# Re-planned interleaving of projections, output rows, layer norm and weighted sums across the 64 units of a sample, with per-row-tile x loads and stores

A Trainium2 kernel in raw Bass, reviewed for correctness before it was run.

## The reference

~~~python
import numpy as np
import jax
import jax.numpy as jnp
def _softmax(x, axis=-1):
    return jax.nn.softmax(x, axis=axis)
def _gelu(x):
    return jax.nn.gelu(x, approximate=True)
def _silu(x):
    return jax.nn.silu(x)
def _sigmoid(x):
    return jax.nn.sigmoid(x)
def _layernorm(x, axis=-1, eps=1e-05):
    m = jnp.mean(x, axis=axis, keepdims=True)
    v = jnp.var(x, axis=axis, keepdims=True)
    return (x - m) / jnp.sqrt(v + eps)
def _scatter_add(tgt, idx, src, axis=0):
    return tgt.at[idx].add(src)
def _segment_sum(src, seg, n):
    return jax.ops.segment_sum(src, seg, n)
kernel_name = 'mk_adj_preln_d1_adj_r2_1c4a02'
def setup_inputs(seed: int=0):
    np.random.seed(seed)
    _w = jnp.asarray
    def _rec_inputs():
        import jax
        import jax.numpy as jnp
        _gk = jax.random.key(seed)
        x = 7.22e-05 + 1 * jax.random.normal(jax.random.fold_in(_gk, 1), (16, 512, 512), jnp.float32)
        _a = jax.random.bernoulli(jax.random.fold_in(_gk, 2), 0.03125, (16, 512, 512))
        _a = jnp.logical_or(_a, jnp.swapaxes(_a, -1, -2))
        _a = jnp.logical_or(_a, jnp.eye(512, dtype=bool))
        _af = _a.astype(jnp.float32)
        _af = _af * jax.random.uniform(jax.random.fold_in(_gk, 3), (16, 512, 512), jnp.float32, 0.05, 4.42607)
        adj = _af
        return (x, adj)
    x, adj = _rec_inputs()
    def _L0_gnn_setup():
        import jax, jax.numpy as jnp
        import numpy as np
        NUM_HEADS = 16
        key = jax.random.key(seed)
        ks = jax.random.split(key, 7)
        B, N, D = (16, 256, 512)
        return {'x': jax.random.normal(ks[0], (B, N, D), dtype=jnp.float32), 'spatial_encoding': jax.random.normal(ks[1], (B, N, N), dtype=jnp.float32), 'edge_encoding': jax.random.normal(ks[2], (B, N, N), dtype=jnp.float32), 'Wq': jax.random.normal(ks[3], (D, D), dtype=jnp.float32) * D ** (-0.5), 'Wk': jax.random.normal(ks[4], (D, D), dtype=jnp.float32) * D ** (-0.5), 'Wv': jax.random.normal(ks[5], (D, D), dtype=jnp.float32) * D ** (-0.5), 'Wo': jax.random.normal(ks[6], (D, D), dtype=jnp.float32) * D ** (-0.5)}
    _L0_gnn_all = _L0_gnn_setup()
    _L0_gnn_in = {k: v for k, v in _L0_gnn_all.items() if k in ('Wq', 'Wk', 'Wv', 'Wo')}
    del _L0_gnn_all
    return {'x': x, 'adj': adj, 'L0_gnn_Wq': _L0_gnn_in['Wq'], 'L0_gnn_Wk': _L0_gnn_in['Wk'], 'L0_gnn_Wv': _L0_gnn_in['Wv'], 'L0_gnn_Wo': _L0_gnn_in['Wo']}
def reference(x, adj, L0_gnn_Wq, L0_gnn_Wk, L0_gnn_Wv, L0_gnn_Wo):
    import jax
    import jax.numpy as jnp
    def _L0_gnn_ref(x, spatial_encoding, edge_encoding, Wq, Wk, Wv, Wo):
        import jax, jax.numpy as jnp
        import numpy as np
        NUM_HEADS = 16
        B, N, D = x.shape
        H = NUM_HEADS
        hd = D // H
        scale = D ** (-0.5)
        def split_heads(t):
            return t.reshape(B, N, H, hd).transpose(0, 2, 1, 3)
        q = split_heads(x @ Wq.T)
        k = split_heads(x @ Wk.T)
        v = split_heads(x @ Wv.T)
        bias = (spatial_encoding + edge_encoding)[:, None]
        a = jnp.einsum('bhnd,bhmd->bhnm', q, k) * scale + bias
        row_nonzero = jnp.any(a != 0, axis=-1, keepdims=True)
        a = jnp.where(row_nonzero, a, -jnp.inf)
        p = jax.nn.softmax(a, axis=-1)
        p = jnp.where(jnp.isnan(p), 0.0, p)
        o = jnp.einsum('bhnm,bhmd->bhnd', p, v)
        o = o.transpose(0, 2, 1, 3).reshape(B, N, D)
        return o @ Wo.T
    h = jnp.maximum(_layernorm(x, axis=-1), 0.0)
    x = x + _L0_gnn_ref(h, adj, adj, L0_gnn_Wq, L0_gnn_Wk, L0_gnn_Wv, L0_gnn_Wo)
    return x
_drawn_inputs = setup_inputs
def setup_inputs(seed=0):
    import zlib
    import numpy as np
    out = dict(_drawn_inputs(seed))
    spreads = {}
    factors = {'L0_gnn_Wq': 3.249, 'L0_gnn_Wk': 3.203}
    for name, (base, spread) in spreads.items():
        noise = np.random.default_rng([zlib.crc32(name.encode()), seed]).standard_normal(out[name].shape)
        drawn = base * np.exp(spread * noise) if base else spread * noise
        out[name] = jnp.asarray(drawn.astype(out[name].dtype))
    for name, factor in factors.items():
        out[name] = (out[name] * factor).astype(out[name].dtype)
    return out
~~~

## The kernel before

This version passed the check below.

~~~python
from contextlib import ExitStack
import concourse.bass as bass
from concourse import mybir
ALU = mybir.AluOpType
ACT = mybir.ActivationFunctionType
F32 = mybir.dt.float32
F32R = mybir.dt.float32r
P = 128
HEADS = 16
EPS = 1e-5
LAG = 3
RING = 4
GROUPS_PER_CHUNK = 4
def graph_attention(nc, x, adj, wq_t, wk_t, wv_t, wo_t, out):
    B, N, D = x.shape
    HD = D // HEADS
    NT = N // P
    KT = D // P
    PER = P // HD
    CHUNKS = HEADS // PER
    UNITS = HEADS * NT
    CU = UNITS // CHUNKS
    GROUPS = UNITS // PER
    PAIRS = GROUPS // 2
    HALF_SCALE = 0.5 * float(D) ** -0.5
    STACK_DMAS = 3 * PER
    assert (N, D, HD, NT, KT, PER, CHUNKS, CU) == (512, 512, 32, 4, 4, 4, 4, 16)
    with ExitStack() as ctx:
        def sb(name, shape, dt=F32):
            return ctx.enter_context(nc.sbuf_tensor(name, shape, dt))
        def ps(name, shape):
            return ctx.enter_context(nc.psum_tensor(name, shape, F32))
        def sem(name):
            return ctx.enter_context(nc.semaphore(name))
        w_hi = {k: sb(f"w{k}_hi", [P, KT, D], F32R) for k in "qkvo"}
        w_lo = {k: sb(f"w{k}_lo", [P, KT, D], F32R) for k in "qkvo"}
        qk_stack = [sb(f"qk_stack{i}", [3 * HD, 2, PER, N], F32R) for i in range(2)]
        q_stack = [stack[:, 0] for stack in qk_stack]
        k_stack = [stack[:, 1] for stack in qk_stack]
        qk_parts = sb("qk_parts", [P, 4, N], F32R)
        q_lo, q_hi, k_hi, k_lo = (qk_parts[:, i, :] for i in range(4))
        hT_hi = sb("hT_hi", [P, KT, N], F32R)
        hT_lo = sb("hT_lo", [P, KT, N], F32R)
        rows = sb("rows", [P, NT, D])
        adj_sb = sb("adj_sb", [P, NT, N])
        v_sb = sb("v_sb", [P, NT, D])
        v_side = sb("v_side", [P, NT, P])
        ring = sb("ring", [P, RING, N])
        pT = sb("pT", [P, 4, PER, N])
        oT = sb("oT", [P, N])
        oT_hi = sb("oT_hi", [P, CHUNKS, N], F32R)
        oT_lo = sb("oT_lo", [P, CHUNKS, N], F32R)
        ident = sb("ident", [P, P])
        stats = sb("stats", [P, NT, 6])
        mean_var = sb("mean_var", [P, NT, 2])
        var_eps = sb("var_eps", [P, NT])
        rstd = sb("rstd", [P, NT])
        shift = sb("shift", [P, NT])
        consts = sb("consts", [P, 3, NT])
        neg_max = sb("neg_max", [P, UNITS])
        row_sum = sb("row_sum", [P, UNITS])
        r_small = sb("r_small", [P, 4, CU])
        shared = sb("shared", [P, N])
        r_row = shared[:, :].rearrange("p (u d) -> p u d", d=HD)
        hT_full = shared
        stage = pT
        s_ps = ps("s_ps", [P, 2, N])
        t_ps = ps("t_ps", [P, 2, N])
        o_ps = ps("o_ps", [P, N])
        proj_ps = ps("proj_ps", [P, 2, N])
        r_ps = ps("r_ps", [P, N])
        ident_ready = sem("ident_ready")
        consts_ready = sem("consts_ready")
        w_in = [sem(f"w_in{i}") for i in range(4)]
        w_hi_done = sem("w_hi_done")
        w_lo_done = sem("w_lo_done")
        x_in = sem("x_in")
        adj_in = [sem(f"adj_in{nt}") for nt in range(NT)]
        stats_done = sem("stats_done")
        aggr_done = sem("aggr_done")
        rstd_done = sem("rstd_done")
        h_done = sem("h_done")
        hT_made = sem("hT_made")
        hT_hi_done = sem("hT_hi_done")
        hT_full_done = sem("hT_full_done")
        hT_lo_done = sem("hT_lo_done")
        q_made = sem("q_made")
        k_made = sem("k_made")
        q_hi_done = sem("q_hi_done")
        k_hi_done = sem("k_hi_done")
        q_lo_done = sem("q_lo_done")
        k_lo_done = sem("k_lo_done")
        stack_in = sem("stack_in")
        v_made = sem("v_made")
        v_copied = sem("v_copied")
        v_moved = sem("v_moved")
        scores = sem("scores")
        neg_a = sem("neg_a")
        probs = sem("probs")
        probs_T = sem("probs_T")
        pT_copied = sem("pT_copied")
        pv = sem("pv")
        r_step = sem("r_step")
        r_done = sem("r_done")
        r_T = sem("r_T")
        r_copied = sem("r_copied")
        oT_done = sem("oT_done")
        oT_hi_done = sem("oT_hi_done")
        oT_lo_done = sem("oT_lo_done")
        o_made = sem("o_made")
        out_done = sem("out_done")
        resid_in = sem("resid_in")
        stored = sem("stored")
        x_t = x.rearrange("b (t p) d -> b p t d", p=P)
        adj_t = adj.rearrange("b (t p) m -> b p t m", p=P)
        out_t = out.rearrange("b (t p) d -> b p t d", p=P)
        def f(ap):
            return ap.bitcast(F32)
        def unit(u):
            c, rest = divmod(u % UNITS, CU)
            nt, j = divmod(rest, PER)
            return c, nt, j
        def samples(eng, body):
            body(0, first=True)
            with eng.Fori(1, B - 1) as b:
                body(b)
            body(B - 1, last=True)
            body(B, drain=True)
        block = ctx.enter_context(nc.Block())
        @block.sync
        def _(sp):
            def load_x(b):
                sp.dma_start(rows[:, :, :], x_t[b]).then_inc(x_in, 16)
            def load_adj(b, nt):
                if not (isinstance(b, int) and b == 0):
                    sp.wait_ge(neg_a, b * UNITS + ((nt + 1) * PER - CU))
                sp.dma_start(adj_sb[:, nt, :], adj_t[b][:, nt, :]).then_inc(adj_in[nt], 16)
            def fill_stack(b, c):
                n = b * CHUNKS + (c + 1)
                sp.wait_ge(q_lo_done, n)
                sp.wait_ge(k_lo_done, n)
                for row, parts in enumerate((slice(1, 3), slice(0, 3, 2), slice(1, 4, 2))):
                    for j in range(PER):
                        sp.dma_start(f(qk_stack[c % 2][row * HD:(row + 1) * HD, :, j, :]),
                                     f(qk_parts[j * HD:(j + 1) * HD, parts, :])).then_inc(stack_in, 16)
            def body(b, first=False, last=False, drain=False):
                if not first:
                    if not drain:
                        sp.wait_ge(hT_made, b * KT + KT)
                    sp.dma_start(rows[:, :, :], x_t[b - 1]).then_inc(resid_in, 16)
                if not drain:
                    fill_stack(b, 1)
                if not first:
                    for nt in range(NT):
                        sp.wait_ge(out_done, b * NT + (nt + 1 - NT))
                        sp.dma_start(out_t[b - 1][:, nt, :], rows[:, nt, :]).then_inc(stored, 16)
                if not last and not drain:
                    if first:
                        sp.wait_ge(hT_made, b * KT + KT)
                    else:
                        sp.wait_ge(stored, b * (16 * NT))
                    load_x(b + 1)
                if not drain:
                    fill_stack(b, 2)
                    fill_stack(b, 3)
                if not last and not drain:
                    load_adj(b + 1, 0)
                    load_adj(b + 1, 1)
                    fill_stack(b + 1, 0)
                    load_adj(b + 1, 2)
                    load_adj(b + 1, 3)
            load_x(0)
            for n, w in enumerate((wq_t, wk_t, wv_t, wo_t)):
                sp.dma_start(stage[:, n], w.rearrange("(t p) n -> p t n", p=P)).then_inc(w_in[n], 16)
            for nt in range(NT):
                load_adj(0, nt)
            fill_stack(0, 0)
            samples(sp, body)
            sp.wait_ge(stored, B * NT * 16)
        @block.tensor
        def _(pe):
            def split_product(out_ps, pairs, part, parts):
                steps = [(l, r) for lhs, rhs in pairs for l, r in ((lhs[0], rhs[0]), (lhs[1], rhs[0]), (lhs[0], rhs[1]))]
                share = len(steps) // parts
                for i in range(part * share, (part + 1) * share):
                    mm = nc.tensor.matmul(out_ps, steps[i][0], steps[i][1], start=(i == 0), stop=(i == len(steps) - 1))
                return mm if part == parts - 1 else None
            def qk(b, c, which, part):
                bank = "qk".index(which)
                if part == 0:
                    pe.wait_ge(hT_lo_done, b * KT + KT)
                    if c > 1:
                        pe.wait_ge((q_lo_done, k_lo_done)[bank], b * CHUNKS + c)
                    if c == 0:
                        pe.wait_ge(hT_full_done, b * KT + (KT - 1 + bank))
                    if c == 1:
                        pe.wait_ge(v_copied, b * (2 * NT) + 2 * (NT - 1 + bank))
                    if c == 2 and not (isinstance(b, int) and b == 0):
                        pe.wait_ge(out_done, b * NT + (bank - 1))
                cols = slice(c * P, (c + 1) * P)
                mm = split_product(proj_ps[:, bank, :],
                                   [((w_hi[which][:, k, cols], w_lo[which][:, k, cols]), (hT_hi[:, k, :], hT_lo[:, k, :]))
                                    for k in range(KT)], part, 4)
                if mm:
                    mm.then_inc((q_made, k_made)[bank], 1)
            def v_rows(b, nt, part):
                if part == 0:
                    if nt < 2:
                        pe.wait_ge((q_lo_done, k_lo_done)[nt], b * CHUNKS + 1)
                    else:
                        pe.wait_ge(v_copied, b * (2 * NT) + 2 * (nt - 1))
                rows = slice(nt * P, (nt + 1) * P)
                mm = split_product(proj_ps[:, nt % 2, :],
                                   [((hT_hi[:, k, rows], hT_lo[:, k, rows]), (w_hi["v"][:, k, :], w_lo["v"][:, k, :]))
                                    for k in range(KT)], part, 2)
                if mm:
                    mm.then_inc(v_made, 1)
            def o_rows(b, nt, part):
                if part == 0:
                    if nt == 0:
                        pe.wait_ge(oT_lo_done, b * CHUNKS + CHUNKS)
                    if nt < 2:
                        if not (isinstance(b, int) and b == B - 1):
                            pe.wait_ge((q_lo_done, k_lo_done)[nt], b * CHUNKS + (CHUNKS + 2))
                    else:
                        pe.wait_ge(out_done, b * NT + (nt - 1))
                rows = slice(nt * P, (nt + 1) * P)
                mm = split_product(proj_ps[:, nt % 2, :],
                                   [((oT_hi[:, k, rows], oT_lo[:, k, rows]), (w_hi["o"][:, k, :], w_lo["o"][:, k, :]))
                                    for k in range(KT)], part, 2)
                if mm:
                    mm.then_inc(o_made, 1)
            def transpose_h(b, k):
                if k == 0:
                    pe.wait_ge(h_done, b * NT + NT)
                if k < 2:
                    if not (isinstance(b, int) and b == 0):
                        pe.wait_ge((q_lo_done, k_lo_done)[k], b * CHUNKS)
                else:
                    pe.wait_ge(hT_full_done, b * KT + (k - 1))
                for nt in range(NT):
                    mm = nc.tensor.transpose(proj_ps[:, k % 2, nt * P:(nt + 1) * P], rows[:, nt, k * P:(k + 1) * P],
                                             ident[:, :])
                mm.then_inc(hT_made, 1)
            def make_scores(b, u):
                c, nt, j = unit(u)
                if u % CU == 0:
                    pe.wait_ge(stack_in, b * (CHUNKS * STACK_DMAS * 16) + (u // CU + 1) * STACK_DMAS * 16)
                if not (isinstance(b, int) and b * UNITS + u < 2):
                    pe.wait_ge(neg_a, b * UNITS + (u - 1))
                nc.tensor.matmul(s_ps[:, u % 2, :], q_stack[c % 2][:, j, nt * P:(nt + 1) * P], k_stack[c % 2][:, j, :],
                                 start=True, stop=True).then_inc(scores, 1)
            def transpose_probs(b, u):
                pe.wait_ge(probs, b * UNITS + (u + 1))
                if not (isinstance(b, int) and b * UNITS + u < 2):
                    pe.wait_ge(pT_copied, b * UNITS + (u - 1))
                for m in range(NT):
                    mm = nc.tensor.transpose(t_ps[:, u % 2, m * P:(m + 1) * P], ring[:, u % RING, m * P:(m + 1) * P],
                                             ident[:, :])
                mm.then_inc(probs_T, 1)
            def spread_r(b, c):
                pe.wait_ge(r_done, b * CHUNKS + (c + 1))
                if not (isinstance(b, int) and b == 0 and c == 0):
                    pe.wait_ge(r_copied, b * CHUNKS + c)
                for nt in range(NT):
                    mm = nc.tensor.transpose(r_ps[:, nt * P:(nt + 1) * P],
                                             r_row[:, nt * PER:(nt + 1) * PER, :].rearrange("p j d -> p (j d)"),
                                             ident[:, :])
                mm.then_inc(r_T, 1)
            def weigh_v(b, p):
                c, half = divmod(p % PAIRS, 2)
                pe.wait_ge(pT_copied, b * UNITS + (p + 1) * 2 * PER)
                if half == 0 and not (isinstance(b, int) and b == 0 and p == 0):
                    pe.wait_ge(oT_done, b * CHUNKS + c)
                if c == CHUNKS - 1 and half == 0:
                    pe.wait_ge(v_moved, b + 1)
                g = 2 * p % 4
                for m in range(NT):
                    for j in range(PER):
                        h = c * PER + j
                        mm = nc.tensor.matmul(o_ps[j * HD:(j + 1) * HD, half * 2 * P:(half + 1) * 2 * P],
                                              v_sb[:, m, h * HD:(h + 1) * HD], pT[:, g:g + 2, j, m * P:(m + 1) * P],
                                              start=(m == 0), stop=(m == NT - 1), skip_group_check=True)
                mm.then_inc(pv, 1)
            def body(b, first=False, last=False, drain=False):
                for u in range(UNITS if not drain else CU):
                    c, t = divmod(u, CU)
                    if not drain and not (last and u == UNITS - 1):
                        make_scores(b, u + 1)
                    if not (first and u < LAG) and not (drain and u >= LAG):
                        transpose_probs(b, u - LAG)
                    if t < 8 and not drain and not (last and c == CHUNKS - 1):
                        nb, ncx = (b, c + 1) if c < CHUNKS - 1 else (b + 1, 0)
                        qk(nb, ncx, "qk"[t // 4], t % 4)
                    if t >= 8 and c == 0 and not first:
                        o_rows(b - 1, (t - 8) // 2, t % 2)
                    if t >= 8 and t % 2 == 0 and c == 2 and not last:
                        transpose_h(b + 1, (t - 8) // 2)
                    if t >= 8 and c == 3 and not last:
                        v_rows(b + 1, (t - 8) // 2, t % 2)
                    if u % 8 == 4 and not (first and u < 12) and not (drain and u > 4):
                        weigh_v(b, (u - 12) // 8)
                    if t == 5 and not (first and c == 0):
                        spread_r(b if c else b - 1, (c - 1) % CHUNKS)
            pe.wait_ge(ident_ready, 2)
            for k in range(KT):
                transpose_h(0, k)
            pe.wait_ge(w_lo_done, 2)
            for which in "qk":
                for part in range(4):
                    qk(0, 0, which, part)
            pe.wait_ge(w_lo_done, 4)
            for nt in range(NT):
                for part in range(2):
                    v_rows(0, nt, part)
            make_scores(0, 0)
            samples(pe, body)
        @block.vector
        def _(dve):
            def split_w(n):
                k = "qkvo"[n]
                dve.wait_ge(w_hi_done, n + 1)
                nc.vector.tensor_tensor(w_lo[k][:, :, :], stage[:, n], f(w_hi[k][:, :, :]),
                                        ALU.subtract).then_inc(w_lo_done, 1)
            def copy_pT(b, u):
                c, nt, j = unit(u)
                g = u // PER
                dve.wait_ge(probs_T, b * UNITS + (u + 1))
                if j == 0 and not (isinstance(b, int) and b * GROUPS + g < 4):
                    dve.wait_ge(pv, b * PAIRS + (g - 2) // 2)
                nc.vector.tensor_copy(pT[:, g % 4, j, :], t_ps[:, u % 2, :]).then_inc(pT_copied, 1)
            def add_adj_and_max(b, u, wait):
                if wait:
                    dve.wait_ge(scores, b * UNITS + (u + 1))
                nc.vector.tensor_tensor_reduce(ring[:, u % RING, :], s_ps[:, u % 2, :], adj_sb[:, unit(u)[1], :], -2.0, 3e38,
                                               ALU.add, ALU.min, neg_max[:, u:u + 1]).then_inc(neg_a, 1)
            def row_stats(b, nt):
                if nt == 0:
                    dve.wait_ge(x_in, b * 16 + 16)
                nc.vector.bn_stats(stats[:, nt, :], rows[:, nt, :]).then_inc(stats_done, 1)
            def aggregate(b):
                if isinstance(b, int):
                    dve.wait_ge(stats_done, b * NT + NT)
                for nt in range(NT):
                    nc.vector.bn_aggr(mean_var[:, nt, :], stats[:, nt, :]).then_inc(aggr_done, 1)
            def split_q(b, c):
                dve.wait_ge(q_hi_done, b * CHUNKS + (c + 1))
                nc.vector.scalar_tensor_tensor(out=q_lo, in0=proj_ps[:, 0, :], scalar=HALF_SCALE, in1=f(q_hi),
                                               op0=ALU.mult, op1=ALU.subtract).then_inc(q_lo_done, 1)
            def split_k(b, c):
                dve.wait_ge(k_hi_done, b * CHUNKS + (c + 1))
                nc.vector.tensor_tensor(k_lo, proj_ps[:, 1, :], f(k_hi), ALU.subtract).then_inc(k_lo_done, 1)
            def invert_sums(b, c):
                cols = slice(c * CU, (c + 1) * CU)
                n = b * (4 * CHUNKS) + 4 * c
                dve.wait_ge(probs, b * UNITS + (c + 1) * CU)
                if not (isinstance(b, int) and b == 0 and c == 0):
                    dve.wait_ge(r_done, b * CHUNKS + c)
                nc.vector.reciprocal(r_small[:, 0, :], row_sum[:, cols]).then_inc(r_step, 1)
                nc.vector.tensor_scalar(r_small[:, 1, :], neg_max[:, cols], 0.0, None, ALU.is_equal).then_inc(r_step, 1)
                dve.wait_ge(r_step, n + 2)
                nc.vector.scalar_tensor_tensor(out=r_small[:, 2, :], in0=row_sum[:, cols], scalar=float(N),
                                               in1=r_small[:, 1, :], op0=ALU.is_equal, op1=ALU.mult).then_inc(r_step, 1)
                dve.wait_ge(r_step, n + 3)
                nc.vector.tensor_scalar(r_small[:, 3, :], r_small[:, 2, :], 0.0, None, ALU.is_equal).then_inc(r_step, 1)
            def normalise_o(b, c):
                dve.wait_ge(r_copied, b * CHUNKS + (c + 1))
                dve.wait_ge(pv, b * PAIRS + (c + 1) * 2)
                nc.vector.tensor_tensor(oT[:, :], o_ps[:, :], oT[:, :], ALU.mult).then_inc(oT_done, 1)
            def move_v(b):
                dve.wait_ge(v_copied, (b + 1) * (2 * NT))
                if not (isinstance(b, int) and b == 0):
                    dve.wait_ge(pv, b * PAIRS)
                nc.vector.tensor_copy(v_sb[:, :, (CHUNKS - 1) * P:D], v_side[:, :, :]).then_inc(v_moved, 1)
            def add_residual(b, nt):
                if nt == 0:
                    dve.wait_ge(resid_in, b * 16 + 16)
                dve.wait_ge(o_made, b * NT + (nt + 1))
                nc.vector.tensor_tensor(rows[:, nt, :], proj_ps[:, nt % 2, :], rows[:, nt, :],
                                        ALU.add).then_inc(out_done, 1)
            def body(b, first=False, last=False, drain=False):
                for u in range(UNITS if not drain else CU + 1):
                    c, t = divmod(u, CU)
                    if not drain:
                        add_adj_and_max(b, u, first and u <= LAG)
                    if c == 1 and t == 14 and not last and not drain:
                        dve.wait_ge(stats_done, b * NT + 2 * NT)
                    if not last and u in (UNITS - 1,):
                        dve.wait_ge(adj_in[0], b * 16 + 32)
                    if not first and not drain and u in (PER - 1, 2 * PER - 1, 3 * PER - 1):
                        dve.wait_ge(adj_in[(u + 1) // PER], b * 16 + 16)
                    if not (first and u < LAG) and not (drain and u >= LAG):
                        copy_pT(b, u - LAG)
                    if t == 2 and not (first and c == 0) and not (drain and c):
                        invert_sums(b if c else b - 1, (c - 1) % CHUNKS)
                    if t == 6 and not (first and c == 0):
                        normalise_o(b if c else b - 1, (c - 1) % CHUNKS)
                    if t in (5, 8) and not drain and not (last and c == CHUNKS - 1):
                        nb, ncx = (b, c + 1) if c < CHUNKS - 1 else (b + 1, 0)
                        (split_q if t == 5 else split_k)(nb, ncx)
                    if c == 0 and t == 7 and not drain:
                        move_v(b)
                    if not first and u in (10, 12, 14, 16):
                        add_residual(b - 1, (u - 10) // 2)
                    if c == 1 and not last and not drain:
                        if t in (10, 11, 12, 13):
                            row_stats(b + 1, t - 10)
                        if t == 14:
                            aggregate(b + 1)
            for nt in range(NT):
                row_stats(0, nt)
            aggregate(0)
            split_w(0)
            split_w(1)
            split_q(0, 0)
            split_k(0, 0)
            split_w(2)
            split_w(3)
            for nt in range(NT):
                dve.wait_ge(adj_in[nt], 16)
            samples(dve, body)
        @block.scalar
        def _(act):
            def round_w(n):
                act.wait_ge(w_in[n], 16)
                nc.scalar.activation(w_hi["qkvo"[n]][:, :, :], stage[:, n], ACT.Copy).then_inc(w_hi_done, 1)
            def exponentials(b, u):
                act.wait_ge(neg_a, b * UNITS + (u + 1))
                nc.scalar.activation(ring[:, u % RING, :], ring[:, u % RING, :], ACT.Exp, bias=neg_max[:, u:u + 1],
                                     scale=-1.0, accum_out=row_sum[:, u:u + 1]).then_inc(probs, 1)
            def normalise(b, nt):
                act.wait_ge(rstd_done, b * 4 + 4)
                nc.scalar.activation(rows[:, nt, :], rows[:, nt, :], ACT.Identity, bias=shift[:, nt:nt + 1],
                                     scale=rstd[:, nt:nt + 1]).then_inc(h_done, 1)
            def round_hT(b, k):
                act.wait_ge(hT_made, b * KT + (k + 1))
                if k == 0 and not (isinstance(b, int) and b == 0):
                    act.wait_ge(k_made, b * CHUNKS)
                nc.scalar.activation(hT_hi[:, k, :], proj_ps[:, k % 2, :], ACT.Relu).then_inc(hT_hi_done, 1)
                if k:
                    act.wait_ge(hT_lo_done, b * KT + k)
                elif not (isinstance(b, int) and b == 0):
                    act.wait_ge(r_T, b * CHUNKS - 2)
                nc.scalar.activation(hT_full[:, :], proj_ps[:, k % 2, :], ACT.Relu).then_inc(hT_full_done, 1)
            def round_q(b, c):
                act.wait_ge(q_made, b * CHUNKS + (c + 1))
                if not (isinstance(b, int) and b == 0 and c == 0):
                    act.wait_ge(stack_in, b * (CHUNKS * STACK_DMAS * 16) + c * STACK_DMAS * 16)
                nc.scalar.activation(q_hi, proj_ps[:, 0, :], ACT.Copy, scale=HALF_SCALE).then_inc(q_hi_done, 1)
            def round_k(b, c):
                act.wait_ge(k_made, b * CHUNKS + (c + 1))
                nc.scalar.activation(k_hi, proj_ps[:, 1, :], ACT.Copy).then_inc(k_hi_done, 1)
            def copy_v(b, nt):
                act.wait_ge(v_made, b * NT + (nt + 1))
                if nt == 0 and not (isinstance(b, int) and b == 0):
                    act.wait_ge(pv, b * PAIRS - 2)
                    act.wait_ge(v_moved, b)
                cut = (CHUNKS - 1) * P
                nc.scalar.activation(v_sb[:, nt, 0:cut], proj_ps[:, nt % 2, 0:cut], ACT.Copy).then_inc(v_copied, 1)
                nc.scalar.activation(v_side[:, nt, :], proj_ps[:, nt % 2, cut:D], ACT.Copy).then_inc(v_copied, 1)
            def copy_r(b, c):
                act.wait_ge(r_T, b * CHUNKS + (c + 1))
                if not (isinstance(b, int) and b == 0 and c == 0):
                    act.wait_ge(oT_lo_done, b * CHUNKS + c)
                nc.scalar.activation(oT[:, :], r_ps[:, :], ACT.Copy).then_inc(r_copied, 1)
            def round_o(b, c):
                act.wait_ge(oT_done, b * CHUNKS + (c + 1))
                if c == 0 and not (isinstance(b, int) and b == 0):
                    act.wait_ge(o_made, b * NT)
                nc.scalar.activation(oT_hi[:, c, :], oT[:, :], ACT.Copy).then_inc(oT_hi_done, 1)
            def body(b, first=False, last=False, drain=False):
                for u in range(UNITS if not drain else CU):
                    c, t = divmod(u, CU)
                    if not drain:
                        exponentials(b, u)
                    if t == 5 and not (first and c == 0):
                        copy_r(b if c else b - 1, (c - 1) % CHUNKS)
                    if t in (4, 7) and not drain and not (last and c == CHUNKS - 1):
                        nb, ncx = (b, c + 1) if c < CHUNKS - 1 else (b + 1, 0)
                        (round_q if t == 4 else round_k)(nb, ncx)
                    if t == 8 and not (first and c == 0):
                        round_o(b if c else b - 1, (c - 1) % CHUNKS)
                    if not last and not drain:
                        if c == 2 and t in (1, 2, 3, 5):
                            normalise(b + 1, (1, 2, 3, 5).index(t))
                        if c == 2 and t in (8, 10, 12, 14):
                            round_hT(b + 1, (t - 8) // 2)
                        if c == 3 and t in (9, 11, 13, 15):
                            copy_v(b + 1, (t - 9) // 2)
            for nt in range(NT):
                normalise(0, nt)
            round_w(0)
            round_w(1)
            for k in range(KT):
                round_hT(0, k)
            round_q(0, 0)
            round_k(0, 0)
            round_w(2)
            round_w(3)
            for nt in range(NT):
                copy_v(0, nt)
            samples(act, body)
        @block.gpsimd
        def _(pool):
            nc.gpsimd.memset(ident[:, :], 0.0).then_inc(ident_ready, 1)
            nc.gpsimd.memset(consts[:, 0, :], EPS).then_inc(consts_ready, 1)
            nc.gpsimd.memset(consts[:, 1, :], -0.5).then_inc(consts_ready, 1)
            nc.gpsimd.memset(consts[:, 2, :], -1.0).then_inc(consts_ready, 1)
            pool.wait_ge(ident_ready, 1)
            nc.gpsimd.affine_select(out=ident[:, :], in_=ident[:, :], compare_op=ALU.not_equal, fill=1.0, base=0,
                                    pattern=[[-1, P]], channel_multiplier=1).then_inc(ident_ready, 1)
            def inverse_deviation(b):
                pool.wait_ge(aggr_done, b * NT + NT)
                nc.gpsimd.tensor_tensor(var_eps[:, :], mean_var[:, :, 1], consts[:, 0, :], ALU.add).then_inc(rstd_done, 1)
                pool.wait_ge(rstd_done, b * 4 + 1)
                nc.gpsimd.tensor_tensor(rstd[:, :], var_eps[:, :], consts[:, 1, :], ALU.pow).then_inc(rstd_done, 1)
                pool.wait_ge(rstd_done, b * 4 + 2)
                nc.gpsimd.tensor_tensor(var_eps[:, :], rstd[:, :], consts[:, 2, :], ALU.mult).then_inc(rstd_done, 1)
                pool.wait_ge(rstd_done, b * 4 + 3)
                nc.gpsimd.tensor_tensor(shift[:, :], mean_var[:, :, 0], var_eps[:, :], ALU.mult).then_inc(rstd_done, 1)
            def split_hT(b, k):
                pool.wait_ge(hT_full_done, b * KT + (k + 1))
                nc.gpsimd.tensor_tensor(hT_lo[:, k, :], hT_full[:, :], f(hT_hi[:, k, :]), ALU.subtract).then_inc(hT_lo_done, 1)
            def repeat_r(b, c):
                pool.wait_ge(r_step, b * (4 * CHUNKS) + 4 * (c + 1))
                if not (isinstance(b, int) and b == 0 and c == 0):
                    pool.wait_ge(r_T, b * CHUNKS + c)
                nc.gpsimd.tensor_tensor(r_row[:, :, :], r_small[:, 0, :].unsqueeze(2).to_broadcast([P, CU, HD]),
                                        r_small[:, 3, :].unsqueeze(2).to_broadcast([P, CU, HD]),
                                        ALU.mult).then_inc(r_done, 1)
            def split_o(b, c):
                pool.wait_ge(oT_hi_done, b * CHUNKS + (c + 1))
                nc.gpsimd.tensor_tensor(oT_lo[:, c, :], oT[:, :], f(oT_hi[:, c, :]), ALU.subtract).then_inc(oT_lo_done, 1)
            def body(b, first=False, last=False, drain=False):
                for c in range(CHUNKS if not drain else 1):
                    if not (first and c == 0):
                        repeat_r(b if c else b - 1, (c - 1) % CHUNKS)
                        split_o(b if c else b - 1, (c - 1) % CHUNKS)
                    if c == 1 and not last and not drain:
                        inverse_deviation(b + 1)
                    if c == 2 and not last and not drain:
                        for k in range(KT):
                            split_hT(b + 1, k)
            pool.wait_ge(consts_ready, 3)
            inverse_deviation(0)
            for k in range(KT):
                split_hT(0, k)
            samples(pool, body)
_INS = ["x", "adj", "wq_t", "wk_t", "wv_t", "wo_t"]
def kernel(x, adj, L0_gnn_Wq, L0_gnn_Wk, L0_gnn_Wv, L0_gnn_Wo):
    import numpy as np
    import concourse.bacc as bacc
    from concourse import mybir as mb
    from concourse.bass_utils import run_bass_kernel_spmd
    given = dict(zip(_INS, (x, adj, *(np.asarray(w).T for w in (L0_gnn_Wq, L0_gnn_Wk, L0_gnn_Wv, L0_gnn_Wo)))))
    nc = bacc.Bacc("TRN2", target_bir_lowering=False, num_devices=1)
    arrays, args = {}, []
    for name in _INS:
        a = np.ascontiguousarray(given[name])
        arrays[f"in_{name}"] = a
        args.append(nc.dram_tensor(f"in_{name}", a.shape, mb.dt.from_np(a.dtype), kind="ExternalInput").ap())
    shape = tuple(np.asarray(x).shape)
    args.append(nc.dram_tensor("out_0", shape, mb.dt.from_np(np.dtype("float32")), kind="ExternalOutput").ap())
    graph_attention(nc, *args)
    r = run_bass_kernel_spmd(nc, [arrays], core_ids=[0])
    return r.results[0]["out_0"]
~~~

## The change

The change spreads the side work (Q/K/V and output projections, layer norm, transposes, P·V) more evenly over the 64 score units of a sample. Explicit slot tables `QK_PLAN`, `O_PLAN`, `STATS_SLOT`, `NORMALISE_SLOT`, `HT_SLOT` and `V_SLOT` replace the modular arithmetic on `t`. x loads and output stores get one semaphore per row tile, `weigh_v` is split over two units, and the h and o products wait only for the K-tiles that each part reads. The last V copy moves into the next sample, and the pool engine splits the first h tile earlier.

~~~diff
--- before.py
+++ after.py
@@ -9,9 +9,15 @@
 HEADS = 16
 EPS = 1e-5
 LAG = 3
 RING = 4
-GROUPS_PER_CHUNK = 4
+QK_PLAN = {(1, "q"): (0, 4, 3), (1, "k"): (4, 4, 7), (2, "q"): (19, 3, 21), (2, "k"): (22, 3, 24),
+           (3, "q"): (25, 4, 32), (3, "k"): (32, 4, 35), (0, "q"): (41, 3, 43), (0, "k"): (44, 4, 47)}
+O_PLAN = ((8, 3), (11, 3), (14, 2), (16, 3))
+STATS_SLOT = 26
+NORMALISE_SLOT = 32
+HT_SLOT = 37
+V_SLOT, V_SLOTS = 48, 4
 def graph_attention(nc, x, adj, wq_t, wk_t, wv_t, wo_t, out):
     B, N, D = x.shape
     HD = D // HEADS
     NT = N // P
@@ -73,9 +79,9 @@
         consts_ready = sem("consts_ready")
         w_in = [sem(f"w_in{i}") for i in range(4)]
         w_hi_done = sem("w_hi_done")
         w_lo_done = sem("w_lo_done")
-        x_in = sem("x_in")
+        x_in = [sem(f"x_in{nt}") for nt in range(NT)]
         adj_in = [sem(f"adj_in{nt}") for nt in range(NT)]
         stats_done = sem("stats_done")
         aggr_done = sem("aggr_done")
         rstd_done = sem("rstd_done")
@@ -109,9 +115,9 @@
         oT_lo_done = sem("oT_lo_done")
         o_made = sem("o_made")
         out_done = sem("out_done")
         resid_in = sem("resid_in")
-        stored = sem("stored")
+        stored = [sem(f"stored{nt}") for nt in range(NT)]
         x_t = x.rearrange("b (t p) d -> b p t d", p=P)
         adj_t = adj.rearrange("b (t p) m -> b p t m", p=P)
         out_t = out.rearrange("b (t p) d -> b p t d", p=P)
         def f(ap):
@@ -128,10 +134,10 @@
             body(B, drain=True)
         block = ctx.enter_context(nc.Block())
         @block.sync
         def _(sp):
-            def load_x(b):
-                sp.dma_start(rows[:, :, :], x_t[b]).then_inc(x_in, 16)
+            def load_x(b, nt):
+                sp.dma_start(rows[:, nt, :], x_t[b][:, nt, :]).then_inc(x_in[nt], 16)
             def load_adj(b, nt):
                 if not (isinstance(b, int) and b == 0):
                     sp.wait_ge(neg_a, b * UNITS + ((nt + 1) * PER - CU))
                 sp.dma_start(adj_sb[:, nt, :], adj_t[b][:, nt, :]).then_inc(adj_in[nt], 16)
@@ -152,83 +158,85 @@
                     fill_stack(b, 1)
                 if not first:
                     for nt in range(NT):
                         sp.wait_ge(out_done, b * NT + (nt + 1 - NT))
-                        sp.dma_start(out_t[b - 1][:, nt, :], rows[:, nt, :]).then_inc(stored, 16)
+                        sp.dma_start(out_t[b - 1][:, nt, :], rows[:, nt, :]).then_inc(stored[nt], 16)
                 if not last and not drain:
-                    if first:
-                        sp.wait_ge(hT_made, b * KT + KT)
-                    else:
-                        sp.wait_ge(stored, b * (16 * NT))
-                    load_x(b + 1)
+                    for nt in range(NT):
+                        if not first:
+                            sp.wait_ge(stored[nt], b * 16)
+                        elif nt == 0:
+                            sp.wait_ge(hT_made, b * KT + KT)
+                        load_x(b + 1, nt)
                 if not drain:
                     fill_stack(b, 2)
                     fill_stack(b, 3)
                 if not last and not drain:
-                    load_adj(b + 1, 0)
-                    load_adj(b + 1, 1)
                     fill_stack(b + 1, 0)
-                    load_adj(b + 1, 2)
-                    load_adj(b + 1, 3)
-            load_x(0)
+                    for nt in range(NT):
+                        load_adj(b + 1, nt)
+            for nt in range(NT):
+                load_x(0, nt)
             for n, w in enumerate((wq_t, wk_t, wv_t, wo_t)):
                 sp.dma_start(stage[:, n], w.rearrange("(t p) n -> p t n", p=P)).then_inc(w_in[n], 16)
             for nt in range(NT):
                 load_adj(0, nt)
             fill_stack(0, 0)
             samples(sp, body)
-            sp.wait_ge(stored, B * NT * 16)
+            for nt in range(NT):
+                sp.wait_ge(stored[nt], B * 16)
         @block.tensor
         def _(pe):
-            def split_product(out_ps, pairs, part, parts):
+            def split_product(out_ps, pairs, part, parts, wait=None):
                 steps = [(l, r) for lhs, rhs in pairs for l, r in ((lhs[0], rhs[0]), (lhs[1], rhs[0]), (lhs[0], rhs[1]))]
+                assert len(steps) % parts == 0
                 share = len(steps) // parts
+                if wait:
+                    done, base = wait
+                    pe.wait_ge(done, base + (((part + 1) * share - 1) // 3 + 1))
                 for i in range(part * share, (part + 1) * share):
                     mm = nc.tensor.matmul(out_ps, steps[i][0], steps[i][1], start=(i == 0), stop=(i == len(steps) - 1))
                 return mm if part == parts - 1 else None
-            def qk(b, c, which, part):
+            def qk(b, c, which, part, parts):
                 bank = "qk".index(which)
                 if part == 0:
-                    pe.wait_ge(hT_lo_done, b * KT + KT)
-                    if c > 1:
-                        pe.wait_ge((q_lo_done, k_lo_done)[bank], b * CHUNKS + c)
                     if c == 0:
                         pe.wait_ge(hT_full_done, b * KT + (KT - 1 + bank))
-                    if c == 1:
+                    elif c == 1:
                         pe.wait_ge(v_copied, b * (2 * NT) + 2 * (NT - 1 + bank))
-                    if c == 2 and not (isinstance(b, int) and b == 0):
+                    elif c == 2 and not (isinstance(b, int) and b == 0):
                         pe.wait_ge(out_done, b * NT + (bank - 1))
+                    else:
+                        pe.wait_ge((q_lo_done, k_lo_done)[bank], b * CHUNKS + c)
                 cols = slice(c * P, (c + 1) * P)
                 mm = split_product(proj_ps[:, bank, :],
                                    [((w_hi[which][:, k, cols], w_lo[which][:, k, cols]), (hT_hi[:, k, :], hT_lo[:, k, :]))
-                                    for k in range(KT)], part, 4)
+                                    for k in range(KT)], part, parts, (hT_lo_done, b * KT) if c == 0 else None)
                 if mm:
                     mm.then_inc((q_made, k_made)[bank], 1)
-            def v_rows(b, nt, part):
+            def v_rows(b, nt, part, parts):
                 if part == 0:
                     if nt < 2:
                         pe.wait_ge((q_lo_done, k_lo_done)[nt], b * CHUNKS + 1)
                     else:
                         pe.wait_ge(v_copied, b * (2 * NT) + 2 * (nt - 1))
                 rows = slice(nt * P, (nt + 1) * P)
                 mm = split_product(proj_ps[:, nt % 2, :],
                                    [((hT_hi[:, k, rows], hT_lo[:, k, rows]), (w_hi["v"][:, k, :], w_lo["v"][:, k, :]))
-                                    for k in range(KT)], part, 2)
+                                    for k in range(KT)], part, parts)
                 if mm:
                     mm.then_inc(v_made, 1)
-            def o_rows(b, nt, part):
+            def o_rows(b, nt, part, parts):
                 if part == 0:
-                    if nt == 0:
-                        pe.wait_ge(oT_lo_done, b * CHUNKS + CHUNKS)
                     if nt < 2:
                         if not (isinstance(b, int) and b == B - 1):
                             pe.wait_ge((q_lo_done, k_lo_done)[nt], b * CHUNKS + (CHUNKS + 2))
                     else:
                         pe.wait_ge(out_done, b * NT + (nt - 1))
                 rows = slice(nt * P, (nt + 1) * P)
                 mm = split_product(proj_ps[:, nt % 2, :],
                                    [((oT_hi[:, k, rows], oT_lo[:, k, rows]), (w_hi["o"][:, k, :], w_lo["o"][:, k, :]))
-                                    for k in range(KT)], part, 2)
+                                    for k in range(KT)], part, parts, (oT_lo_done, b * CHUNKS) if nt == 0 else None)
                 if mm:
                     mm.then_inc(o_made, 1)
             def transpose_h(b, k):
                 if k == 0:
@@ -266,54 +274,58 @@
                     mm = nc.tensor.transpose(r_ps[:, nt * P:(nt + 1) * P],
                                              r_row[:, nt * PER:(nt + 1) * PER, :].rearrange("p j d -> p (j d)"),
                                              ident[:, :])
                 mm.then_inc(r_T, 1)
-            def weigh_v(b, p):
+            def weigh_v(b, p, part):
                 c, half = divmod(p % PAIRS, 2)
-                pe.wait_ge(pT_copied, b * UNITS + (p + 1) * 2 * PER)
-                if half == 0 and not (isinstance(b, int) and b == 0 and p == 0):
-                    pe.wait_ge(oT_done, b * CHUNKS + c)
-                if c == CHUNKS - 1 and half == 0:
-                    pe.wait_ge(v_moved, b + 1)
+                if part == 0:
+                    pe.wait_ge(pT_copied, b * UNITS + (p + 1) * 2 * PER)
+                    if half == 0 and not (isinstance(b, int) and b == 0 and p == 0):
+                        pe.wait_ge(oT_done, b * CHUNKS + c)
+                    if c == CHUNKS - 1 and half == 0:
+                        pe.wait_ge(v_moved, b + 1)
                 g = 2 * p % 4
-                for m in range(NT):
+                for m in (2 * part, 2 * part + 1):
                     for j in range(PER):
                         h = c * PER + j
                         mm = nc.tensor.matmul(o_ps[j * HD:(j + 1) * HD, half * 2 * P:(half + 1) * 2 * P],
                                               v_sb[:, m, h * HD:(h + 1) * HD], pT[:, g:g + 2, j, m * P:(m + 1) * P],
                                               start=(m == 0), stop=(m == NT - 1), skip_group_check=True)
-                mm.then_inc(pv, 1)
+                if part == 1:
+                    mm.then_inc(pv, 1)
             def body(b, first=False, last=False, drain=False):
-                for u in range(UNITS if not drain else CU):
-                    c, t = divmod(u, CU)
+                for u in range(UNITS if not drain else sum(O_PLAN[-1])):
+                    t = u % CU
                     if not drain and not (last and u == UNITS - 1):
                         make_scores(b, u + 1)
                     if not (first and u < LAG) and not (drain and u >= LAG):
                         transpose_probs(b, u - LAG)
-                    if t < 8 and not drain and not (last and c == CHUNKS - 1):
-                        nb, ncx = (b, c + 1) if c < CHUNKS - 1 else (b + 1, 0)
-                        qk(nb, ncx, "qk"[t // 4], t % 4)
-                    if t >= 8 and c == 0 and not first:
-                        o_rows(b - 1, (t - 8) // 2, t % 2)
-                    if t >= 8 and t % 2 == 0 and c == 2 and not last:
-                        transpose_h(b + 1, (t - 8) // 2)
-                    if t >= 8 and c == 3 and not last:
-                        v_rows(b + 1, (t - 8) // 2, t % 2)
-                    if u % 8 == 4 and not (first and u < 12) and not (drain and u > 4):
-                        weigh_v(b, (u - 12) // 8)
-                    if t == 5 and not (first and c == 0):
-                        spread_r(b if c else b - 1, (c - 1) % CHUNKS)
+                    if u % 8 in (3, 4) and not (first and u < 11) and not (drain and u > 4):
+                        weigh_v(b, (u - 11) // 8, u % 8 - 3)
+                    if t == 3 and not (first and u < CU) and not (drain and u > CU):
+                        spread_r(b if u > CU else b - 1, (u // CU - 1) % CHUNKS)
+                    for (c, which), (start, slots, _) in QK_PLAN.items():
+                        if start <= u < start + slots and not drain and not (last and c == 0):
+                            qk(b if c else b + 1, c, which, u - start, slots)
+                    for nt, (start, slots) in enumerate(O_PLAN):
+                        if start <= u < start + slots and not first:
+                            o_rows(b - 1, nt, u - start, slots)
+                    if not last and not drain:
+                        if HT_SLOT <= u < HT_SLOT + KT:
+                            transpose_h(b + 1, u - HT_SLOT)
+                        if u >= V_SLOT:
+                            v_rows(b + 1, (u - V_SLOT) // V_SLOTS, (u - V_SLOT) % V_SLOTS, V_SLOTS)
             pe.wait_ge(ident_ready, 2)
             for k in range(KT):
                 transpose_h(0, k)
             pe.wait_ge(w_lo_done, 2)
             for which in "qk":
                 for part in range(4):
-                    qk(0, 0, which, part)
+                    qk(0, 0, which, part, 4)
             pe.wait_ge(w_lo_done, 4)
             for nt in range(NT):
                 for part in range(2):
-                    v_rows(0, nt, part)
+                    v_rows(0, nt, part, 2)
             make_scores(0, 0)
             samples(pe, body)
         @block.vector
         def _(dve):
@@ -334,10 +346,9 @@
                     dve.wait_ge(scores, b * UNITS + (u + 1))
                 nc.vector.tensor_tensor_reduce(ring[:, u % RING, :], s_ps[:, u % 2, :], adj_sb[:, unit(u)[1], :], -2.0, 3e38,
                                                ALU.add, ALU.min, neg_max[:, u:u + 1]).then_inc(neg_a, 1)
             def row_stats(b, nt):
-                if nt == 0:
-                    dve.wait_ge(x_in, b * 16 + 16)
+                dve.wait_ge(x_in[nt], b * 16 + 16)
                 nc.vector.bn_stats(stats[:, nt, :], rows[:, nt, :]).then_inc(stats_done, 1)
             def aggregate(b):
                 if isinstance(b, int):
                     dve.wait_ge(stats_done, b * NT + NT)
@@ -378,35 +389,36 @@
                 dve.wait_ge(o_made, b * NT + (nt + 1))
                 nc.vector.tensor_tensor(rows[:, nt, :], proj_ps[:, nt % 2, :], rows[:, nt, :],
                                         ALU.add).then_inc(out_done, 1)
             def body(b, first=False, last=False, drain=False):
-                for u in range(UNITS if not drain else CU + 1):
-                    c, t = divmod(u, CU)
+                for u in range(UNITS if not drain else sum(O_PLAN[-1]) + 1):
+                    t = u % CU
                     if not drain:
                         add_adj_and_max(b, u, first and u <= LAG)
-                    if c == 1 and t == 14 and not last and not drain:
+                    if u == STATS_SLOT + NT and not last and not drain:
                         dve.wait_ge(stats_done, b * NT + 2 * NT)
-                    if not last and u in (UNITS - 1,):
+                    if not last and u == UNITS - 1:
                         dve.wait_ge(adj_in[0], b * 16 + 32)
                     if not first and not drain and u in (PER - 1, 2 * PER - 1, 3 * PER - 1):
                         dve.wait_ge(adj_in[(u + 1) // PER], b * 16 + 16)
                     if not (first and u < LAG) and not (drain and u >= LAG):
                         copy_pT(b, u - LAG)
-                    if t == 2 and not (first and c == 0) and not (drain and c):
-                        invert_sums(b if c else b - 1, (c - 1) % CHUNKS)
-                    if t == 6 and not (first and c == 0):
-                        normalise_o(b if c else b - 1, (c - 1) % CHUNKS)
-                    if t in (5, 8) and not drain and not (last and c == CHUNKS - 1):
-                        nb, ncx = (b, c + 1) if c < CHUNKS - 1 else (b + 1, 0)
-                        (split_q if t == 5 else split_k)(nb, ncx)
-                    if c == 0 and t == 7 and not drain:
+                    if t == 1 and not (first and u < CU) and not (drain and u > CU):
+                        invert_sums(b if u > CU else b - 1, (u // CU - 1) % CHUNKS)
+                    if t == 5 and not (first and u < CU) and not (drain and u > CU):
+                        normalise_o(b if u > CU else b - 1, (u // CU - 1) % CHUNKS)
+                    for (c, which), (_, _, rounded) in QK_PLAN.items():
+                        if u == rounded + 1 and not drain and not (last and c == 0):
+                            (split_q if which == "q" else split_k)(b if c else b + 1, c)
+                    if u == 7 and not drain:
                         move_v(b)
-                    if not first and u in (10, 12, 14, 16):
-                        add_residual(b - 1, (u - 10) // 2)
-                    if c == 1 and not last and not drain:
-                        if t in (10, 11, 12, 13):
-                            row_stats(b + 1, t - 10)
-                        if t == 14:
+                    for nt, (start, slots) in enumerate(O_PLAN):
+                        if u == start + slots and not first:
+                            add_residual(b - 1, nt)
+                    if not last and not drain:
+                        if STATS_SLOT <= u < STATS_SLOT + NT:
+                            row_stats(b + 1, u - STATS_SLOT)
+                        if u == STATS_SLOT + NT:
                             aggregate(b + 1)
             for nt in range(NT):
                 row_stats(0, nt)
             aggregate(0)
@@ -469,25 +481,27 @@
                     act.wait_ge(o_made, b * NT)
                 nc.scalar.activation(oT_hi[:, c, :], oT[:, :], ACT.Copy).then_inc(oT_hi_done, 1)
             def body(b, first=False, last=False, drain=False):
                 for u in range(UNITS if not drain else CU):
-                    c, t = divmod(u, CU)
+                    t = u % CU
                     if not drain:
                         exponentials(b, u)
-                    if t == 5 and not (first and c == 0):
-                        copy_r(b if c else b - 1, (c - 1) % CHUNKS)
-                    if t in (4, 7) and not drain and not (last and c == CHUNKS - 1):
-                        nb, ncx = (b, c + 1) if c < CHUNKS - 1 else (b + 1, 0)
-                        (round_q if t == 4 else round_k)(nb, ncx)
-                    if t == 8 and not (first and c == 0):
-                        round_o(b if c else b - 1, (c - 1) % CHUNKS)
+                    if t == 4 and not (first and u < CU):
+                        copy_r(b if u > CU else b - 1, (u // CU - 1) % CHUNKS)
+                    if t == 6 and not (first and u < CU):
+                        round_o(b if u > CU else b - 1, (u // CU - 1) % CHUNKS)
+                    for (c, which), (_, _, rounded) in QK_PLAN.items():
+                        if u == rounded and not drain and not (last and c == 0):
+                            (round_q if which == "q" else round_k)(b if c else b + 1, c)
+                    if u == 0 and not first and not drain:
+                        copy_v(b, NT - 1)
                     if not last and not drain:
-                        if c == 2 and t in (1, 2, 3, 5):
-                            normalise(b + 1, (1, 2, 3, 5).index(t))
-                        if c == 2 and t in (8, 10, 12, 14):
-                            round_hT(b + 1, (t - 8) // 2)
-                        if c == 3 and t in (9, 11, 13, 15):
-                            copy_v(b + 1, (t - 9) // 2)
+                        if NORMALISE_SLOT <= u < NORMALISE_SLOT + NT:
+                            normalise(b + 1, u - NORMALISE_SLOT)
+                        if HT_SLOT <= u < HT_SLOT + KT:
+                            round_hT(b + 1, u - HT_SLOT)
+                        if u in (V_SLOT + 5, V_SLOT + 8, V_SLOT + 12):
+                            copy_v(b + 1, (u - V_SLOT - 4) // V_SLOTS)
             for nt in range(NT):
                 normalise(0, nt)
             round_w(0)
             round_w(1)
@@ -534,13 +548,16 @@
             def body(b, first=False, last=False, drain=False):
                 for c in range(CHUNKS if not drain else 1):
                     if not (first and c == 0):
                         repeat_r(b if c else b - 1, (c - 1) % CHUNKS)
+                    if c == 2 and not last and not drain:
+                        split_hT(b + 1, 0)
+                    if not (first and c == 0):
                         split_o(b if c else b - 1, (c - 1) % CHUNKS)
                     if c == 1 and not last and not drain:
                         inverse_deviation(b + 1)
                     if c == 2 and not last and not drain:
-                        for k in range(KT):
+                        for k in range(1, KT):
                             split_hT(b + 1, k)
             pool.wait_ge(consts_ready, 3)
             inverse_deviation(0)
             for k in range(KT):
~~~

## The check

The check is the build for the chip, then a run in the instruction-level simulator with its race detector on. The run must end, and the outputs must be finite and agree with the reference within bounds. The ways it can end:

A. it passes
B. a data race: two accesses to the same memory (SBUF, PSUM or DRAM) that nothing orders, a PSUM bank conflict among them
C. a semaphore race: a wait that different increments can meet, or an increment or clear that is not ordered with a wait and can change what the wait sees
D. deadlock or hang: instructions wait on each other for ever, whether the build finds the cycle, the simulator stops, or the run times out
E. NaN or inf turns up in an output or on the way
F. wrong values: finite, but they differ from the reference by more than the check allows
G. a read of memory that was never written or still holds another tile's data, or an access out of bounds
H. the build refuses the kernel: no space, an operand or instruction that the hardware rules do not allow, or a check of the builder such as low-precision accumulation
I. the chip stops the program with an error

## The review, before the run

Below, u is the unit inside a sample and b the sample.

**proj_ps banks (highest risk).**
- Bank 0 order: (1,q) u0–3, o0 u8–10, o2 u14–15, (2,q) u19–21, (3,q) u25–28, h0 u37, h2 u39, (0,q) u41–43, v0 u48–51, v2 u56–59.
- Bank 1 order: (1,k) u4–7, o1 u11–13, o3 u16–18, (2,k) u22–24, (3,k) u32–35, h1 u38, h3 u40, (0,k) u44–47, v1, v3.
- No two accumulations overlap in one bank.
- Each hand-over has a wait. (1,q) needs `v_copied` ≥ 8b+6, from the copy at ACT u60. (1,k) needs 8b+8, from `copy_v(b, NT - 1)` at u0. o0/o1 need `q_lo_done`/`k_lo_done` 4b+2.
- (2,q) and (2,k) need `out_done` 4b−1 and 4b, which are rows 2 and 3 of the previous sample. For b=0 the code falls to the `else` and waits for 2.
- The removed `q_lo_done` wait for c=2 is implied through o0.
- In the drain, o0/o1 skip the bank wait. PE has already waited on `stack_in` for chunk 3, which follows both splits.

**Partial waits.** `((part + 1) * share - 1) // 3 + 1` with share 4 gives 2, 3, 4, and with share 3 gives 1, 2, 3, 4. Those match the K-tiles touched, three steps per tile. All 12-step products divide by 2, 3 and 4. Chunks 1–3 dropped `hT_lo_done`, but PE has already passed the full count in chunk 0.

**`shared` (r_row and hT_full).** `round_hT(b+1, 0)` at ACT u37 waits `r_T` ≥ 4b+2, produced at PE u35. `repeat_r(b, 2)` follows `split_hT(b+1, 3)` in pool order.

**Pool reorder.** `split_hT(b+1, 0)` needs ACT u37. `split_o(b, 1)` needs `round_o` at ACT u38, which precedes `round_hT` k=1 there. k=1 then needs `hT_lo_done` from k=0, already issued. There is no cycle.

**weigh_v halves.** Pair p runs at u=8p+11 and 8p+12; p=−1 falls at u3/u4 of the next body. `pT_copied` is waited in part 0 for all eight units, the last copied at DVE u=8p+10. No other matmul targets `o_ps` between the parts, so the start bits survive. `pv` rises only after part 1. `normalise_o` at t=5 follows part 1 at t=4.

**v_sb and v_side.** `copy_v(b+1, 0)` at u53 waits `pv` ≥ 8(b+1)−2; pair 5 ends at PE u52. Row tile 3 is copied at u0 of the next body. It is waited by (1,k) at u4 and by `move_v` at u7, before `weigh_v` first reads it at u12. The first body gets all four copies in the prologue.

**rows.** `load_x(b+1, nt)` waits `stored[nt]` ≥ 16b, exactly the b-th store of that tile. The first body waits `hT_made` once for all tiles. `row_stats` waits its own `x_in[nt]`. The last body's stores are not waited before the drain's reload of `rows`, but the earlier, passing version had the same sequence on the same queue. The final wait of 16B per tile counts every store.

**oT_hi and oT_lo.** `round_o(b, 0)` at u22 waits `o_made` ≥ 4b; the last output row ends at PE u18.

**Deadlock, SP order.** `fill_stack(b+1, 0)` (DVE u48) now precedes `load_adj` (`neg_a` 52, 56, 60, 64), and DVE needs tile 0 only after its u63 reduction. The resid load is issued before `fill_stack(b, 1)`. x loads need `out_done` from DVE u19, and stats start at u26. (3,q) is rounded at u32 because it needs the chunk 2 stack, whose last split is at DVE u25.

**Stack buffers.** Each refill follows a K product that PE issues after the last score matmul on that buffer.

**Drain ranges.** PE runs u0–18, DVE u0–19 and ACT u0–15. These cover o3 (16–18), its residual (19) and `round_o` (6). No stale use of the removed `c` variable remains.

**Numerics, space and dtypes.** Accumulation order is unchanged. Six semaphores are added.

The least trusted place is the u32–u48 stretch, where stack refill, layer norm, transposes and the shared buffer chain through five engines. Each link traced forward in time.

Chances: A 88%, B 4%, C 1%, D 4%, E 0.5%, F 1.5%, G 0.5%, H 0.4%, I 0.1%.

Forecast: A.

## The result

The version passed the check.

## Why

The pass shows that the simulator run ended and that its race detector reported nothing unordered. No run with a part left out is shown, so the explanations below come from counting the code, and every slip named is not run.

**PSUM projection banks.** The slots in `QK_PLAN`, `O_PLAN`, `HT_SLOT` and `V_SLOT` never let two accumulations overlap in one half of `proj_ps`. Each next user waits for the last reader; in the drain `o_rows` skips that wait for rows 0 and 1, but PE has already passed `stack_in` for chunk 3, which follows both splits. In bank 0, `o_rows` nt=2 ends at u15 and is read by `add_residual` at u16. The chunk-2 Q product at u19 waits `out_done` ≥ 4b−1, which is that read. For b=0 the `else` branch waits for the chunk-1 split instead. A count one lower would no longer name that read, though PE's wait on `neg_a` ≥ 64b+19 in `make_scores` at u19 also follows it in VectorE's order.

**Partial waits.** `((part + 1) * share - 1) // 3 + 1` gives 2, 3, 4 for three parts and 1, 2, 3, 4 for four, because each K-tile supplies three steps. Leaving out the `+ 1` would let a part read a tile of `hT_lo` or `oT_lo` not yet split.

**Pool against ScalarE.** Pool runs `split_hT(b + 1, 0)`, then `split_o(b, 1)`, then the other three splits. In ScalarE's code `round_o` stands at u38, before `round_hT` k=1. k=2, at u39, is the first that needs a split that lies behind `split_o`. Had `round_o` stayed at `t == 8`, it would stand at u40. ScalarE would then stop at u39 on `hT_lo_done`, pool would stop at `split_o` on `oT_hi_done`, and the increment would lie behind ScalarE's own wait: a deadlock.

**Split `weigh_v`.** `pv` still rises once per pair, under `if part == 1:`. The start flag is only at m=0, and no other matmul touches `o_ps` between the halves. `copy_pT` counts pairs through `pv`, so an increment in both parts would let that wait pass before the pair it names is finished; its wait on `probs_T`, for a transpose that PE issues after that pair, would still protect the `pT` slot.

**The carried V copy.** `copy_v(b, NT - 1)` at u0 runs in every body but the first, whose copies are in the prologue, and the drain, which needs none. The chunk-1 K product at u4 waits `v_copied` ≥ 8b+8, which also covers the first `weigh_v` read at u11. A guard that skipped the copy in the last body would hang PE there.

**Per-tile x and stores.** `stored[nt]` reaches 16b after the store in body b, and `load_x(b + 1, nt)` waits exactly that; in the first body, which stores nothing, the loads wait for `hT_made` instead. Each `row_stats` waits its own `x_in[nt]`. With separate semaphores, one tile's completions cannot stand in for another's.

**Buffer reuse.** `round_hT(b + 1, 0)` waits `k_made` ≥ 4(b+1), so the chunk-3 K product that ends at u35 has read `hT_hi` and `hT_lo`. It also waits `r_T` ≥ 4b+2 before `hT_full` reuses `shared`.

**An unstated order that survived.** Past the first units VectorE does not wait on `scores`. It relies on PE issuing `make_scores(b, u + 1)` before `transpose_probs(b, u - LAG)`, and on the earlier wait on `probs_T`. The change keeps these two first in each unit.

The evidence does not settle whether the new plan is faster. It also does not show whether every wait is needed.

## On a chip

The last body's stores from `rows` and the drain's reload of `rows` have no wait on `stored` between them; both are on the SP queue. The Trainium skill's page "DMA: Bandwidth & Descriptors" says a later descriptor's completion implies the earlier one has finished reading, but only within one queue of one engine, and it recommends completion semaphores for ordering. The code suggests both transfers split the 128 partitions alike, yet the page does not say that the later write starts only after the earlier read, no chip run is shown, and neither is any timing.

## The review in hindsight

The forecast of A was right. The deciding step was listing every user of both `proj_ps` banks in slot order and matching each hand-over to a wait with its count, followed by the pool/ScalarE order, "`split_o(b, 1)` needs `round_o` at ACT u38, which precedes `round_hT` k=1 there."

Two links were left thinner than the rest. The review never names the `k_made` wait that protects `hT_hi` and `hT_lo` when the next sample's tiles are written, although the chunk-3 K product ends only two slots earlier. It also does not mention that VectorE's score reads hang on the order of `make_scores` and `transpose_probs` in PE's unit.

The unwaited stores before the drain's reload were closed by "the earlier, passing version had the same sequence on the same queue." That held in the simulator check, and the order of these DMAs on the queue did not change, but it is an argument from a previous pass and not from an ordering in the code.

## What to carry to other kernels

When side work is moved between slots of an interleaved schedule, list the users of each PSUM bank and each reused buffer in the new order, and match every hand-over to a wait with its count. For each pair of in-order engines that wait on each other, write both instruction orders side by side, because moving one call can put an increment behind the wait that needs it. When one step is split into parts, check that its completion still counts once. Check the first, last and drain bodies separately for work carried across samples.
